# A change to a kernel

A Trainium2 kernel in raw Bass. Each change is traced through the code before it is run; then its result is given, and at the end why.

## The kernel

This version passes the check below. Parts that the changes do not touch are left out, as marked.

~~~python
from contextlib import ExitStack
import concourse.bass as bass
from concourse import mybir
F32 = mybir.dt.float32
BF16 = mybir.dt.bfloat16
I32 = mybir.dt.int32
U32 = mybir.dt.uint32
ALU = mybir.AluOpType
ACT = mybir.ActivationFunctionType
X = mybir.AxisListType.X
P = 128
MAGIC = 1.5 * 2.0 ** 23
# ... lines 13 to 20 left out
):
    B, S, D = x.shape
    C = ctx_in.shape[1]
    H = w1.shape[0]
    E = Wg.shape[1]
    DC, HC = D // P, H // P
    NT = B * S // P
    TB = S // P
    G = 4
    GB = TB // G
    NG = NT // G
    DV = D + C
    K = 2
    SLOTS = B * S * K
    TILES = (SLOTS + E * (P - 1)) // P
    U = 3
    TURN = 2 * U
    assert D == 256 and S == 1024 and H == 1024 and TILES % U == 0 and TB == GB * G
    EW = 2 * DC * H + 2 * HC * D
# ... lines 40 to 45 stand in the diff
    out_tiles = out.rearrange("b (t p) d -> p (b t) d", p=P)
    with ExitStack() as stack:
        def sem(name):
            return stack.enter_context(nc.semaphore(name))
        def keep(name, shape, dt=F32):
            return stack.enter_context(nc.sbuf_tensor(name, shape, dt))
        ps = stack.enter_context(nc.psum_tensor("ps", [P, 8, 512], F32))
        def bank(k):
            return ps[:, k, :]
        def bank16(k):
            return ps[:, k, :].bitcast(BF16)
        res = keep("res", [P, NT, D])
        EWS = keep("EWS", [P, E, EW], BF16)
# ... lines 59 to 71 left out
        e2b_s = keep("e2b_s", [E, D])
        zero_col = keep("zero_col", [P, 1])
        def expert_w1(e, part):
            return EWS[:, e, part * DC * H:(part + 1) * DC * H].rearrange("p (c h) -> p c h", c=DC)
        def expert_w2(e, part):
            base = 2 * DC * H + part * HC * D
# ... lines 78 to 86 left out
        def carve(sizes, place=spare):
            at, views = 0, []
            for n in sizes:
                views.append(place[:, at:at + n])
                at += n
            assert at <= place.shape[1]
            return views
        early3 = ExitStack()
        stack.enter_context(early3)
        def sb3(name, shape, dt=F32):
            return early3.enter_context(nc.sbuf_tensor(name, shape, dt))
# ... lines 98 to 107 left out
        def sb12(name, shape, dt=F32):
            return st12.enter_context(nc.sbuf_tensor(name, shape, dt))
# ... lines 110 to 133 left out
        def sb1(name, shape, dt=F32):
            return s1.enter_context(nc.sbuf_tensor(name, shape, dt))
# ... lines 136 to 149 left out
        s1.close()
        y2_v, v2_v, _, g2_v, bb2_v, b1_v = carve([2 * H, 2 * H, NG * G * D + NG * DC * G * P - 4 * H, H, H, H])
# ... lines 152 to 154 left out
        s2 = ExitStack()
        def sb2(name, shape, dt=F32):
            return s2.enter_context(nc.sbuf_tensor(name, shape, dt))
# ... lines 158 to 165 left out
        vmax = sb2("vmax", [P, 2])
        sx2 = sb2("sx2", [P, 2])
        outscale = sb2("outscale", [P, 2])
# ... lines 169 to 176 stand in the diff
        Pr, PT = P_v, PT_v
        ffT = first_v.rearrange("p (g c s) -> p g c s", g=GB, c=DC)
        preT = then_v.rearrange("p (g c s) -> p g c s", g=GB, c=DC)
        split3 = then_v.bitcast(BF16).rearrange("p (g j n) -> p g j n", g=GB, j=G)
        s3 = ExitStack()
        def sb3o(name, shape, dt=F32):
            return s3.enter_context(nc.sbuf_tensor(name, shape, dt))
        VP = sb3o("VP", [P, TB, DV])
        acc = sb3o("acc", [P, B, GB, G, D])
        s2raw = sb3o("s2raw", [P, B, GB, G, C])
        negmax = sb3o("negmax", [P, TB])
        rowsum = sb3o("rowsum", [P, TB])
        rowinv = sb3o("rowinv", [P, TB])
# ... lines 190 to 192 left out
        s3.close()
        early3.close()
        s5 = ExitStack()
        def sb5(name, shape, dt=F32):
            return s5.enter_context(nc.sbuf_tensor(name, shape, dt))
        NTK = NT * K
        weight = sb5("weight", [P, NT, K])
# ... lines 200 to 246 stand in the diff
        both = EWS[:, 0, :].bitcast(F32).rearrange("p (g j k d) -> p g j k d", g=2, j=G, k=K)
        stage_done, waited_alone = sem("stage_done"), sem("waited_alone")
# ... lines 249 to 251 left out
        block_in = [sem("block_in0"), sem("block_in1")]
        block_high, block_split = sem("block_high"), sem("block_split")
# ... lines 254 to 267 left out
        c_scores, c_max, c_exp, c_pT_psum, c_pT, c_att, c_acc = (sem(n) for n in (
            "c_scores", "c_max", "c_exp", "c_pT_psum", "c_pT", "c_att", "c_acc"))
# ... lines 270 to 273 left out
        d_pre, d_hT, d_norm3, d_relu, d_n4, d_hi, d_lo, d_n4T, d_stored = (sem(n) for n in (
            "d_pre", "d_hT", "d_norm3", "d_relu", "d_n4", "d_hi", "d_lo", "d_n4T", "d_stored"))
# ... lines 276 to 278 left out
        r_shift, r_combine, r_cT_psum, r_cT, r_b2, r_b2_in = (sem(n) for n in (
            "r_shift", "r_combine", "r_cT_psum", "r_cT", "r_b2", "r_b2_in"))
# ... lines 281 to 287 left out
        def wait_alone(eng, s, n):
            eng.wait_ge(s, n)
            eng.sem_inc(waited_alone, 1)
# ... lines 291 to 297 stand in the diff
                self.full = [sem(f"{name}_full{k}") for k in range(size)]
                self.read = [sem(f"{name}_read{k}") for k in range(size)]
# ... lines 300 to 305 left out
            def bank(self, *which):
                return bank(self.first + self.use(*which) % self.size)
# ... lines 308 to 312 left out
            def fill(self, eng, *which):
# ... lines 314 to 316 left out
                return self.bank(*which), self.full[n % self.size]
        a_ring = Ring("a_ring", 0, 6, (("hT", 2), ("scores", 1), ("pT", 1), ("att", 2), ("qT", 1)), NG)
        d_ring = Ring("d_ring", 5, 3, (("pT", 1), ("att", 2), ("nT", 2), ("pre", 2), ("ff", 2), ("n4T", 2),
                                       ("logits", 1)), GB)
        def cols(ap, n):
# ... lines 322 to 327 stand in the diff
        def _(sp):
            def vec(dst, src, s):
                sp.dma_start(dst, src.partition_broadcast(P)).then_inc(s, 16)
            def mat(dst, src, s):
                sp.dma_start(dst, src.rearrange("(c p) n -> p c n", p=P)).then_inc(s, 16)
            def group_in(g):
                sp.dma_start(res[:, G * g:G * (g + 1), :], x_tiles[:, G * g:G * (g + 1), :]).then_inc(in_x[g], 16)
            group_in(0)
            sp.dma_start(ctx_s, ctx_in.rearrange("b c d -> c b d")).then_inc(in_first, 16)
# ... lines 337 to 349 left out
            sp.dma_start(bias_rows[0:E * HC, :], e1b.rearrange("e (m p) -> (e m) p", p=P)).then_inc(in_w, 16)
            sp.dma_start(bias_rows[E * HC:E * HC + DC, :], f1b.rearrange("(c p) -> c p", p=P)).then_inc(in_w, 16)
# ... lines 352 to 354 left out
            for dst, src in ((F1_s, F1), (F2_s, F2), (Wg_s, Wg)):
                mat(dst[:], src, in_late)
# ... lines 357 to 363 stand in the diff
                else:
                    f0 = (k - EBLK // 2) * (HC // 2) * P
                    sp.dma_start(stage_in[:, s, :].rearrange("p (m d) -> p m d", m=HC // 2),
# ... lines 367 to 398 stand in the diff
                             choice_rows[g * G * P * K:(g + 1) * G * P * K, :].rearrange(
                                 "(j p k) d -> p j (k d)", p=P, k=K)).then_inc(z_in[g], 16)
            for g in range(2, NT // G):
                sp.wait_ge(z_sum, g - 1)
                sp.dma_start(both[:, g % 2, :, :, :].rearrange("p j k d -> p j (k d)"),
                             choice_rows[g * G * P * K:(g + 1) * G * P * K, :].rearrange(
                                 "(j p k) d -> p j (k d)", p=P, k=K)).then_inc(z_in[g % 2], 16)
            for g in range(NT // G):
                sp.wait_ge(z_sum, g + 1)
                sp.dma_start(out_tiles[:, g * G:(g + 1) * G, :], res[:, g * G:(g + 1) * G, :]).then_inc(z_out, 16)
            sp.wait_ge(z_out, 16 * (NT // G))
        @block.gpsimd
        def _(pool):
# ... lines 412 to 419 left out
            pool.affine_select(out=ident[:], in_=ident[:], compare_op=ALU.not_equal, fill=1.0,
                               base=0, pattern=[[-1, P]], channel_multiplier=1)
            pool.affine_select(out=ident16[:], in_=ident16[:], compare_op=ALU.not_equal, fill=1.0,
                               base=0, pattern=[[-1, P]], channel_multiplier=1)
            pool.affine_select(out=causal[:], in_=causal[:], compare_op=ALU.is_ge, fill=MASKED,
                               base=0, pattern=[[-1, P]], channel_multiplier=1)
            pool.drain().then_inc(const_made, 1)
            def rsqrt(dst, var, a, c, half, done):
# ... lines 428 to 436 stand in the diff
                rsqrt(rstd[:, g, :], moments[:, g, :, 1], a, c, minus_half[:], a_rstd)
            def a_add_b2(g):
                pool.wait_ge(a_centred, g + 1)
                r = res[:, G * g:G * (g + 1), :]
# ... lines 441 to 447 left out
            for n, w_s in enumerate((w1_s, w2_s)):
# ... lines 449 to 459 left out
            stage_end(pool, END_1)
# ... lines 461 to 463 left out
            def stage2_tile(t, u, following, e, k):
                wait_alone(pool, f_scaled, t + 1)
# ... lines 466 to 472 stand in the diff
                for k in range(EBLK):
                    stage2_tile(EBLK * e + k, k % 2, True, e, k)
            for k in range(EBLK):
# ... lines 476 to 481 stand in the diff
            def d_rsqrt(b, g, n):
                pool.wait_ge(d_moments[g], 4 * b + n + 1)
                rsqrt(rstd[:, GB + g, :], moments[:, GB + g, :, 1], 1.0, L1_EPS if n < 3 else LN_EPS,
                      minus_half[:], d_rstd[g])
# ... lines 486 to 489 left out
            for b in range(B + 1):
                if b < B:
                    for g in range(GB):
# ... lines 493 to 508 stand in the diff
            pool.iota(iota_e[:], pattern=[[1, E]], base=0, channel_multiplier=0,
                      allow_small_or_imprecise_dtypes=True)
            pool.iota(iota_p[:], pattern=[[1, P]], base=0, channel_multiplier=0,
# ... lines 512 to 518 stand in the diff
            pool.drain()
# ... lines 520 to 529 stand in the diff
                    out=rows_in[:, u, :], out_offset=None, in_=split_rows,
                    in_offset=bass.IndirectOffsetOnAxis(ap=src_now[:, u:u + 1], axis=0)).then_inc(m_rows[u], 16)
            def scatter(j, u, before):
                wait_alone(pool, m_y, j + 1)
                if before is not None:
                    wait_alone(pool, m_out[(u - 1) % U], before)
# ... lines 536 to 542 left out
            with pool.Fori(0, TILES // U - 2) as i:
# ... lines 544 to 546 left out
            for j in range(TILES - 2 * U + 1, TILES):
                if j + U < TILES:
                    gather(j + U, j % U)
                scatter(j, j % U, 16 * ((j - 1) // U + 1))
            for u in range(U):
                pool.wait_ge(m_out[u], 16 * (TILES // U))
# ... lines 553 to 560 stand in the diff
                3: lambda at: (act.activation(tqT[:].rearrange("p b c k -> p (b c k)"), at[:, 0:DC * B * C], ACT.Copy),),
                4: lambda at: (act.activation(w_sum, at[:, 0:2], ACT.Copy),),
                9: lambda at: (act.activation(expert_b1[:], at[:, 0:E * HC], ACT.Copy),
                               act.activation(f1b_s[:], at[:, E * HC:E * HC + DC], ACT.Copy)),
                10: lambda at: (act.activation(K2T.rearrange("p c k -> p (c k)"), at[:, 0:DC * B * C], ACT.Copy),),
                11: lambda at: (act.activation(V2[:].rearrange("p b d -> p (b d)"), at[0:C, :], ACT.Copy),),
                12: lambda at: (act.activation(M1[:].rearrange("p c d -> p (c d)"), at, ACT.Copy),),
                13: lambda at: (act.activation(A2.rearrange("p c k -> p (c k)"), at[:, 0:DC * B * C], ACT.Copy,
                                               scale=float(C) ** -0.5),),
            }
            def su_copy(n):
                act.wait_ge(su_psum, n + 1)
                at = bank(6 + n % 2)
                if n in su_to:
                    su_to[n](at)
                elif n in SU_TRANSPOSED:
                    act.activation(raw[SU_TRANSPOSED[n] + "T"].rearrange("p c d -> p (c d)"), at, ACT.Copy)
                elif n == 14:
                    for b in range(B):
                        act.activation(WVA[:, b, :, D:DV], at[:, 0:DC * B * C].rearrange(
                            "p (c b k) -> p c b k", c=DC, b=B)[:, :, b, :], ACT.Copy)
                        act.activation(WVA[:, b, :, 0:D], raw["Wv1"], ACT.Copy)
                elif n < 17:
                    act.activation(T1[:, n - 15, :], bank16(6 + n % 2), ACT.Copy)
                else:
                    m = 4 * (n - 17)
                    act.activation(T2[:, m:m + 4, :].rearrange("p m d -> p (m d)"), bank16(6 + n % 2), ACT.Copy)
# ... lines 588 to 618 left out
            for g in range(NG):
                act.wait_ge(a_total, g + 1)
                for h in range(2):
                    a_ring.wait(act, 0, g, "att", h)
                    for j in (2 * h, 2 * h + 1):
                        last = act.activation(h1[:, g, j, :],
                                              a_ring.bank(0, g, "att", h)[:, (j % 2) * D:(j % 2 + 1) * D],
# ... lines 626 to 630 left out
            for n, (w_s, t_s) in enumerate(((w1_s, t1_s), (w2_s, t2_s))):
# ... lines 632 to 638 left out
            stage_end(act, END_1)
            def gelu(t, u):
                act.wait_ge(f_hidden, t + 1)
                act.activation(y2[:, u, :], ps[:, 2 * u:2 * u + 2, :].rearrange("p a n -> p (a n)"),
# ... lines 643 to 648 left out
            def stage2_tile(t, u, ahead, e, k):
                if ahead >= 2:
                    square(t + 2, u)
# ... lines 652 to 658 stand in the diff
            gelu(1, 1)
            square(0, 0)
# ... lines 661 to 663 left out
            with act.Fori(0, NT // EBLK - 1) as e:
                for k in range(EBLK):
                    stage2_tile(EBLK * e + k, k % 2, 3, e, k)
            for k in range(EBLK):
                t = NT - EBLK + k
                stage2_tile(t, k % 2, NT - 1 - t, NT // EBLK - 1, k)
            stage_end(act, END_2)
            def c_copy_nT(b, g):
                act.wait_ge(c_nT_psum, GB * b + g + 1)
                for c in range(DC):
                    last = act.activation(nT[:, c, g * 512:(g + 1) * 512], bank(DC * g + c), ACT.Copy)
                last.then_inc(c_nT, 1)
            def c_copy_qm(b, k):
                o, g = k % DC, k // DC
                act.wait_ge(c_qm_psum, DC * GB * b + k + 1)
                act.activation(QmT[:, o, g * 512:(g + 1) * 512], bank((4 + k) % 5), ACT.Copy,
                               scale=float(S) ** -0.5).then_inc(c_qm, 1)
            def c_copy_vp(b, i):
                act.wait_ge(c_vp_psum, TB * b + i + 1)
                act.activation(VP[:, i, :], bank((8 + i) % 5)[:, 0:DV], ACT.Copy).then_inc(c_vp, 1)
            def c_tile(b, i):
                L = (i + 1) * P
                act.wait_ge(c_max, TB * b + i + 1)
                if i:
                    act.wait_ge(c_pT_psum, TB * b + i)
                act.activation(Pr[:, 0:L], ps[:, 0:2, :].rearrange("p a n -> p (a n)")[:, 0:L], ACT.Exp,
                               bias=negmax[:, i:i + 1], accum_out=rowsum[:, i:i + 1]).then_inc(c_exp, 1)
                act.wait_ge(c_pT_psum, TB * b + i + 1)
                act.activation(PT[:, 0:L], ps[:, 2:4, :].rearrange("p a n -> p (a n)")[:, 0:L],
                               ACT.Copy).then_inc(c_pT, 1)
# ... lines 694 to 706 left out
            def d_copy_nT(b, g):
                d_copy(b, g, "nT", lambda c: ffT[:, g, c, :], DC, d_nT)
            def d_copy_pre(b, g):
                if b:
                    act.wait_ge(d_stored, 16 * GB * b)
# ... lines 712 to 714 left out
            def d_relu_norm3(b, g):
                act.wait_ge(d_norm3, GB * b + g + 1)
                act.activation(acc[:, b, g, :, :], acc[:, b, g, :, :], ACT.Relu).then_inc(d_relu, 1)
            def d_high(b, g):
                act.wait_ge(d_n4, GB * b + g + 1)
                act.activation(split3[:, g, :, 0:D], acc[:, b, g, :, :], ACT.Copy).then_inc(d_hi, 1)
            for b in range(B):
# ... lines 722 to 734 left out
                c_copy_qm(b, 3)
                for i in range(TB):
# ... lines 737 to 743 stand in the diff
                    if i < 2:
                        d_copy_nT(y, i)
                    elif i == 2:
                        d_copy_pre(y, 0)
                    elif i == 3:
                        d_copy_pre(y, 1)
                    elif i == 5:
                        d_relu_norm3(y, 0)
                    elif i == 6:
                        d_relu_norm3(y, 1)
                    elif i == 7:
                        d_high(y, 0)
                        d_high(y, 1)
# ... lines 757 to 772 stand in the diff
                    last = act.activation(hid[:, v, m * P:(m + 1) * P],
                                          bank(2 + 2 * v + m // 4)[:, (m % 4) * P:(m % 4 + 1) * P],
# ... lines 775 to 779 left out
            with act.Fori(0, TILES // TURN) as i:
                for q in range(TURN):
                    hidden(TURN * i + q, q % 2, expert_of(TURN * i + q))
            for j in range(TILES // TURN * TURN, TILES):
                hidden(j, j % 2, expert_of(j))
            stage_end(act, END_5)
        @block.vector
        def _(dve):
# ... lines 788 to 799 left out
            def res_tile(g):
                return lambda j: res[:, G * g + j, :]
# ... lines 802 to 866 left out
            stage_end(dve, END_1)
# ... lines 868 to 872 left out
            def finish(t, u):
                dve.wait_ge(f_y, t + 1)
                r = res[:, bass.ds(t, 1), :].rearrange("p o d -> p (o d)")
                dve.scalar_tensor_tensor(r, bank(6 + u)[:, 0:D], outscale[:, u:u + 1], r, ALU.mult, ALU.add)
# ... lines 877 to 887 left out
            def hidden_row(t, u, ahead, reused, before):
                if ahead >= 1:
                    start_row(t + 1, 1 - u, ahead - 1)
                v = v2[:, u, :]
                dve.drain()
                dve.wait_ge(f_rstd, t + 1)
# ... lines 894 to 899 stand in the diff
                dve.tensor_scalar(vmax[:, u:u + 1], vmax[:, u:u + 1], 1e-5, 1.0 / 127.0, ALU.max, ALU.mult)
                dve.drain()
                dve.reciprocal(sx2[:, u:u + 1], vmax[:, u:u + 1])
                dve.tensor_scalar(outscale[:, u:u + 1], vmax[:, u:u + 1], wscale[:, 1:2], gates[:, 2:3],
# ... lines 904 to 911 stand in the diff
            dve.drain()
# ... lines 913 to 923 stand in the diff
            def c_moments_of(b, g):
                group_moments(lambda j: res[:, TB * b + G * g + j, :], g, c_moments)
            def c_normalise(b, g):
                dve.wait_ge(c_rstd, GB * b + g + 1)
                normalise(lambda j: n3[:, G * g + j, :], lambda j: res[:, TB * b + G * g + j, :], g)
                dve.drain().then_inc(c_n, 1)
            def c_attended(b, i):
                g, j = i // G, i % G
                dve.wait_ge(c_att, TB * b + i + 1)
                dve.reciprocal(rowinv[:, i:i + 1], rowsum[:, i:i + 1])
                dve.drain()
                o = bank(4)
                dve.scalar_tensor_tensor(acc[:, b, g, j, :], o[:, 0:D], rowinv[:, i:i + 1], n3[:, i, :],
                                         ALU.mult, ALU.add)
                dve.tensor_scalar(s2raw[:, b, g, j, :], o[:, D:DV], rowinv[:, i:i + 1], None, ALU.mult
                                  ).then_inc(c_acc, 1)
            def c_tile(b, i):
                L = (i + 1) * P
                dve.wait_ge(c_scores, TB * b + i + 1)
                dve.tensor_reduce(negmax[:, i:i + 1], ps[:, 0:2, :].rearrange("p a n -> p (a n)")[:, 0:L],
# ... lines 944 to 946 left out
            def d_shift_scores(b, g):
# ... lines 948 to 950 left out
                dve.tensor_tensor(s2raw[:, b, g, :, :], s2raw[:, b, g, :, :], cols(top3[:, g, :], C),
# ... lines 952 to 1012 left out
            def d_low(b, g):
                dve.wait_ge(d_hi, GB * b + g + 1)
                dve.tensor_tensor(split3[:, g, :, D:2 * D], acc[:, b, g, :, :], split3[:, g, :, 0:D],
                                  ALU.subtract).then_inc(d_lo, 1)
# ... lines 1017 to 1074 left out
            dve.tensor_tensor(pe_exp[:], logits[:], cols(gsum[:], E), ALU.subtract).then_inc(r_shift, 1)
# ... lines 1076 to 1093 left out
            dve.tensor_tensor(count[:], onehot[:, :, 0, :], onehot[:, :, 1, :], ALU.add).then_inc(r_count, 1)
# ... lines 1095 to 1100 left out
            dve.tensor_tensor(combine[:], picked[:, :, 0, :], picked[:, :, 1, :], ALU.add).then_inc(r_combine, 1)
# ... lines 1102 to 1120 left out
            while shift < E:
                dve.tensor_copy(eend[:, 1 - a2, 0:shift], eend[:, a2, 0:shift])
                dve.tensor_tensor(eend[:, 1 - a2, shift:E], eend[:, a2, shift:E], eend[:, a2, 0:E - shift], ALU.add)
                dve.drain()
                a2, shift = 1 - a2, 2 * shift
            ends = eend[:, a2, :]
            dve.tensor_tensor(ended[:], cols(iota_j[:], E), ends.unsqueeze(1).to_broadcast([P, TILES, E]),
                              ALU.is_ge)
            dve.tensor_tensor(etiles[:], ends, etiles[:], ALU.subtract)
            dve.drain()
            dve.tensor_reduce(tile_expert_f[:], ended[:], X, ALU.add)
            dve.tensor_tensor(prefix[:], upto, count_total(ps, NT, E), ALU.subtract)
            dve.drain()
            dve.tensor_scalar(tile_expert[:], tile_expert_f[:], E - 1.0, None, ALU.min)
            dve.tensor_tensor(prefix[:], bank(0)[:, 0:NT * E].rearrange("p (t e) -> p t e", t=NT), prefix[:],
                              ALU.add)
            dve.drain().then_inc(r_expert, 1)
            dve.scalar_tensor_tensor(prefix[:], etiles[:].unsqueeze(1).to_broadcast([P, NT, E]), float(P),
                                     prefix[:], ALU.mult, ALU.add)
            dve.drain()
            dve.tensor_tensor(picked[:], onehot[:], prefix[:].unsqueeze(2).to_broadcast([P, NT, K, E]), ALU.mult)
            dve.drain()
            dve.tensor_reduce(place[:], picked[:], X, ALU.add)
            dve.drain()
            dve.tensor_scalar(place_hi[:], place[:], 1.0 / P, -0.5 + 0.5 / P, ALU.mult, ALU.add)
            dve.drain()
            dve.tensor_scalar(place_hi[:], place_hi[:], MAGIC, -MAGIC, ALU.add, ALU.add)
            dve.drain()
            dve.scalar_tensor_tensor(place_lo[:], place_hi[:], -float(P), place[:], ALU.mult, ALU.add)
            hi_flat = place_hi[:].rearrange("p t k -> p (t k)")
# ... lines 1151 to 1159 stand in the diff
                    dve.wait_ge(r_hot_used, q - 1)
                dve.tensor_tensor(hot_lo[:, q % 2, :, :], iota_p[:].unsqueeze(1).to_broadcast([P, 8, P]),
                                  cols(lo_flat[:, 8 * q:8 * q + 8], P), ALU.is_equal).then_inc(r_hot, 1)
# ... lines 1163 to 1168 stand in the diff
            dve.tensor_tensor(dst_f[:], dst_f[:], code[:], ALU.add)
            dve.tensor_scalar(src_f[:], src_f[:], MAGIC, -MAGIC, ALU.add, ALU.add)
            dve.drain()
# ... lines 1172 to 1189 stand in the diff
                                bank16(6 * (j[1] % 2))[:, 0:4 * P]).then_inc(m_xT, 1)
            def name_rows(j):
                dve.tensor_copy(src_now[:, j[1] % U:j[1] % U + 1], src_row[:, bass.ds(j[0], 1)]).then_inc(m_src, 1)
            def split_hidden(j):
# ... lines 1194 to 1197 left out
                dve.tensor_copy(hi, hid[:, v, :])
                dve.drain()
                dve.tensor_tensor(lo, hid[:, v, :], hi, ALU.subtract).then_inc(m_hid16, 1)
            def take_y(j, stored):
# ... lines 1202 to 1204 left out
                    dve.wait_ge(m_out[u], 16 * stored)
                dve.tensor_copy(dst_now[:, u:u + 1], dst_row[:, bass.ds(j[0], 1)])
# ... lines 1207 to 1212 stand in the diff
                if j:
                    take_y((j - 1, j - 1), (j - 1) // U or None)
# ... lines 1215 to 1217 left out
            with dve.Fori(1, TILES // TURN - 1) as i:
# ... lines 1219 to 1224 left out
            for j in range((TILES // TURN - 1) * TURN, TILES):
                take_y((j - 1, j - 1), (j - 1) // U)
                if j + 2 < TILES:
                    take_xT((j + 2, j + 2))
                if j + U < TILES:
                    name_rows((j + U, j + U))
                split_hidden((j, j))
            take_y((TILES - 1, TILES - 1), (TILES - 1) // U)
            stage_end(dve, END_5)
            for g in range(NT // G):
                dve.wait_ge(z_in[g % 2], 16 * (g // 2 + 1))
                for k in range(K):
                    for j in range(G):
                        t = G * g + j
                        dve.scalar_tensor_tensor(res[:, t, :], both[:, g % 2, j, k, :], weight[:, t, k:k + 1],
                                                 res[:, t, :], ALU.mult, ALU.add)
# ... lines 1241 to 1243 left out
        def _(pe):
# ... lines 1245 to 1415 left out
            def c_queries(b, g):
                pe.wait_ge(c_nT, GB * b + g + 1)
                if b and g == 0:
                    pe.wait_ge(c_acc, TB * b)
# ... lines 1420 to 1422 left out
            def c_values(b, i):
                if 1 <= i <= 4:
                    pe.wait_ge(c_qm, DC * GB * b + i)
                elif i > 4:
                    pe.wait_ge(c_vp, TB * b + i - 4)
# ... lines 1428 to 1441 left out
            def c_tile(b, i):
                pe.wait_ge(c_exp, TB * b + i + 1)
# ... lines 1444 to 1449 left out
                pe.wait_ge(c_pT, TB * b + i + 1)
                if i:
                    pe.wait_ge(c_acc, TB * b + i)
# ... lines 1453 to 1502 left out
            for b in range(B):
# ... lines 1504 to 1517 left out
                pe.wait_ge(c_vp, TB * (b + 1))
                c_score(b, 0)
                for i in range(TB):
# ... lines 1521 to 1525 left out
                    elif i == 2:
                        d_first(y, 0)
                        d_first(y, 1)
                    elif i == 3:
                        d_second(y, 0)
                    elif i == 4:
# ... lines 1532 to 1537 left out
            for part in (d_probsT, d_attention, d_norm2T, d_first, d_second, d_norm4T, d_gate_logits):
                for g in range(GB):
                    part(B - 1, g)
            stage_end(pe, END_3)
            pe.wait_ge(r_const, 1)
            pe.wait_ge(r_count, 1)
            flat_count = count[:].rearrange("p t e -> p (t e)")
            pe.matmul(bank(0)[:, 0:NT * E], strictly_lower[:], flat_count, start=True, stop=True)
            pe.matmul(bank(1)[:, 0:NT * E], ones5[:], flat_count, start=True, stop=True).then_inc(r_prefix, 1)
            pe.wait_ge(r_combine, 1)
# ... lines 1548 to 1571 stand in the diff
                for n in range(2 * DC):
                    last = pe.transpose(bank16(6 * (j[1] % 2))[:, n * P:(n + 1) * P],
# ... lines 1574 to 1577 left out
            def first_product(j, e):
# ... lines 1579 to 1581 left out
                for m in range(HC):
                    dst = bank(2 + 2 * v + m // 4)[:, (m % 4) * P:(m % 4 + 1) * P]
                    terms = [(w(c, m), xT[:, u, a, c, :]) for c in range(DC) for w, a in ((hi, 0), (hi, 1), (lo, 0))]
                    for n, (lhsT, rhs) in enumerate(terms):
                        last = pe.matmul(dst, lhsT, rhs, start=(n == 0), stop=(n == len(terms) - 1))
                last.then_inc(m_hid_psum, 1)
            def second_product(j, e):
# ... lines 1589 to 1592 left out
                for n, (lhsT, rhs) in enumerate(terms):
                    last = pe.matmul(bank(1)[:, 0:D], lhsT, rhs, start=(n == 0), stop=(n == len(terms) - 1))
                last.then_inc(m_y_psum, 1)
            def step(j0, q, turn, e_now):
                e_next = expert_of((j0 + 1, q + 1))
                if turn is not None:
                    tile_in((j0 + 2, q + 2), turn)
                first_product((j0 + 1, q + 1), e_next)
# ... lines 1601 to 1606 stand in the diff
            with pe.Fori(0, TILES // TURN) as i:
                e = expert_of((TURN * i, 0))
                for q in range(TURN):
                    e = step(TURN * i + q, q, 2 * i + (q + 2) // U, e)
            rest = TILES // TURN * TURN
            e = expert_of((rest, rest))
            for j in range(rest, TILES - 1):
                e = step(j, j, (j + 2) // U if j + 2 < TILES else None, e)
            second_product((TILES - 1, TILES - 1), e)
            stage_end(pe, END_5)
def count_total(ps, NT, E):
    return ps[:, 1, 0:NT * E].rearrange("p (t e) -> p t e", t=NT)
# ... lines 1619 to 1621 left out
def expert_w1_at(EWS, e, part, DC, H):
    flat = EWS[:].rearrange("p e n -> p (e n)")
    return lambda c, m: flat[:, bass.ds(e * EWS.shape[2] + part * DC * H + c * H + m * P, P)]
def expert_w2_at(EWS, e, part, DC, H, HC, D):
    flat = EWS[:].rearrange("p e n -> p (e n)")
    return lambda m: flat[:, bass.ds(e * EWS.shape[2] + 2 * DC * H + part * HC * D + m * D, D)]
# ... lines 1628 to 1644 left out
    for i, (shape, dtype) in enumerate(_OUTS):
# ... lines 1646 to 1651 left out
~~~

## The check

Each version is built for the chip and then run in the instruction-level simulator with its race detector on. The run must end, and the outputs must be finite and agree with the reference within bounds. A version can fail by a data race, a semaphore race, a deadlock, NaN or inf, wrong values, a read of memory that it has not written, or a refusal by the build. The simulator fills memory that was never written with NaN and refuses most reads of bytes that still belong to an earlier tile. The race detector takes semaphore waits and drains, with what follows from them, as order. Queue order serves between TensorE's matmuls and transposes, except in the row-tile case below; on another engine it does not order a compute instruction's write after an earlier compute instruction's read, whatever the distance. It also counts as data races, when nothing orders them, two engines on one PSUM bank and 32-partition quadrant, reads included; two matmuls from different row tiles of one tiling mode into one bank and quadrant; and two Pool instructions in which different Q7 cores both read or both write the same 16 partitions, the cores being counted from each operand's start partition. A wait on an engine's compute instruction covers its earlier compute instructions. Most reads of SBUF or PSUM bytes last written under another tensor's name are refused, padding included.

## Change 1, to the kernel above

~~~diff
--- before.py
+++ after.py
@@ -40,6 +40,7 @@
     BLK = 1024
     EBLK = EW // 2 // BLK
     EARLY = 5
+    ORDER = list(range(EARLY)) + list(range(EARLY + 1, E)) + [EARLY]
     split_rows = nc.dram_tensor("split_rows", (B * S, 2 * D), BF16, kind="Internal").ap()
     choice_rows = nc.dram_tensor("choice_rows", (SLOTS + P, D), F32, kind="Internal").ap()
     x_tiles = x.rearrange("b (t p) d -> p (b t) d", p=P)
@@ -169,8 +170,9 @@
         square_out = sb2("square_out", [P, 2, H], BF16)
         s2.close()
         st12.close()
-        nT_v, QmT_v, n_v, P_v, PT_v, first_v, then_v = carve(
-            [DC * S, DC * S, TB * D, S, S, GB * DC * G * P, GB * DC * G * P])
+        first_v, then_v, nT_v, QmT_v, n_v, P_v, PT_v = carve(
+            [GB * DC * G * P, GB * DC * G * P, DC * S, DC * S, TB * D, S, S])
+        assert 2 * GB * DC * G * P <= EW // 2
         nT = nT_v.rearrange("p (c s) -> p c s", c=DC)
         QmT = QmT_v.rearrange("p (c s) -> p c s", c=DC)
         n3 = n_v.rearrange("p (t d) -> p t d", t=TB)
@@ -200,47 +202,45 @@
         src_row = sb5("src_row", [P, TILES], I32)
         dst_row = sb5("dst_row", [P, TILES], I32)
         tile_expert = sb5("tile_expert", [P, TILES], I32)
-        s4 = ExitStack()
-        def sb4(name, shape, dt=F32):
-            return s4.enter_context(nc.sbuf_tensor(name, shape, dt))
-        pe_exp = sb4("pe_exp", [P, NT, E])
-        gsum = sb4("gsum", [P, NT])
-        gtop = sb4("gtop", [P, NT, 8])
-        gidx = sb4("gidx", [P, NT, 8], U32)
-        gidx_f = sb4("gidx_f", [P, NT, K])
-        onehot = sb4("onehot", [P, NT, K, E])
-        count = sb4("count", [P, NT, E])
-        tiles_upto = sb4("tiles_upto", [P, 2, NT, E])
-        denom = sb4("denom", [P, NT])
-        combine = sb4("combine", [P, NT, E])
-        combineT = sb4("combineT", [E, NT, P])
-        strictly_lower = sb4("strictly_lower", [P, P])
-        ones5 = sb4("ones5", [P, P])
-        iota_e = sb4("iota_e", [P, E])
-        iota_p = sb4("iota_p", [P, P])
-        iota_j = sb4("iota_j", [P, TILES])
-        token_code = sb4("token_code", [P, NT, K])
-        etiles = sb4("etiles", [P, E])
-        eend = sb4("eend", [P, 2, E])
-        prefix = sb4("prefix", [P, NT, E])
-        place = sb4("place", [P, NT, K])
-        picked = sb4("picked", [P, NT, K, E])
-        place_hi = sb4("place_hi", [P, NT, K])
-        place_lo = sb4("place_lo", [P, NT, K])
-        hot_lo = sb4("hot_lo", [P, 2, 8, P])
-        hot_hi = sb4("hot_hi", [P, NTK, TILES])
-        code = sb4("code", [P, TILES])
-        pad_row = sb4("pad_row", [P, 1])
-        src_f = sb4("src_f", [P, TILES])
-        dst_f = sb4("dst_f", [P, TILES])
-        ended = sb4("ended", [P, TILES, E])
-        tile_expert_f = sb4("tile_expert_f", [P, TILES])
-        s4.close()
+        pe_exp = sb5("pe_exp", [P, NT, E])
+        gsum = sb5("gsum", [P, NT])
+        gtop = sb5("gtop", [P, NT, 8])
+        gidx = sb5("gidx", [P, NT, 8], U32)
+        gidx_f = sb5("gidx_f", [P, NT, K])
+        onehot = sb5("onehot", [P, NT, K, E])
+        count = sb5("count", [P, NT, E])
+        tiles_upto = sb5("tiles_upto", [P, 2, NT, E])
+        denom = sb5("denom", [P, NT])
+        combine = sb5("combine", [P, NT, E])
+        combineT = sb5("combineT", [E, NT, P])
+        strictly_lower = sb5("strictly_lower", [P, P])
+        ones5 = sb5("ones5", [P, P])
+        iota_e = sb5("iota_e", [P, E])
+        iota_p = sb5("iota_p", [P, P])
+        iota_j = sb5("iota_j", [P, TILES])
+        code_in = sb5("code_in", [P, NT, K])
+        code_tile = sb5("code_tile", [P, NT, K])
+        etiles = sb5("etiles", [P, E])
+        eend = sb5("eend", [P, 2, E])
+        prefix = sb5("prefix", [P, NT, E])
+        place = sb5("place", [P, NT, K])
+        picked = sb5("picked", [P, NT, K, E])
+        place_hi = sb5("place_hi", [P, NT, K])
+        place_lo = sb5("place_lo", [P, NT, K])
+        hot_hi = sb5("hot_hi", [P, NTK, TILES], BF16)
+        coded = sb5("coded", [P, NTK, 2, TILES], BF16)
+        code = sb5("code", [P, TILES])
+        pad_row = sb5("pad_row", [P, 1])
+        src_f = sb5("src_f", [P, TILES])
+        dst_f = sb5("dst_f", [P, TILES])
+        ended = sb5("ended", [P, TILES, E])
+        tile_expert_f = sb5("tile_expert_f", [P, TILES])
         src_now = sb5("src_now", [P, U], I32)
         dst_now = sb5("dst_now", [P, U], I32)
         rows_in = sb5("rows_in", [P, U, 2 * D], BF16)
         xT = sb5("xT", [P, U, 2, DC, P], BF16)
         hid = sb5("hid", [P, 2, HC * P])
+        hot_lo = hid[:, 0, :].bitcast(BF16).rearrange("p (u k n) -> p u k n", u=2, k=8)
         hid16 = sb5("hid16", [P, 2, 2, HC, P], BF16)
         rows_out = sb5("rows_out", [P, U, D])
         s5.close()
@@ -291,7 +291,7 @@
         def stage_end(eng, n):
             eng.drain().then_inc(stage_done, 1)
             wait_alone(eng, stage_done, 5 * n)
-        END_1, END_2, END_3, END_4, END_5 = 1, 2, 3, 4, 5
+        END_1, END_2, END_3, END_5 = 1, 2, 3, 4
         class Ring:
             def __init__(self, name, first, size, steps, groups):
                 self.first, self.size, self.steps, self.groups = first, size, steps, groups
@@ -322,6 +322,8 @@
             return ap.unsqueeze(len(ap.shape)).to_broadcast(list(ap.shape) + [n])
         def rows4(ap):
             return ap.unsqueeze(1).to_broadcast([P, G, ap.shape[-1]])
+        B2_BANKS = (4, 6, 0, 4)
+        LATE = (E - 1 - EARLY) * EBLK
         SU_TRANSPOSED = {1: "W", 5: "Wq1", 6: "Wk1", 7: "Wq2", 8: "Wv1"}
         block = stack.enter_context(nc.Block())
         @block.sync
@@ -357,7 +359,7 @@
             sp.dma_start(e2b_s[:], e2b).then_inc(in_late, 16)
             for dst, src in ((f2b_s, f2b), (gamma_s, gamma), (beta_s, beta), (bg_s, bg)):
                 vec(dst[:], src, in_late)
-            def load_block(e, k):
+            def load_block(n, e, k):
                 s = k % 2
                 if k < EBLK // 2:
                     sp.dma_start(stage_in[:, s, :], E1[e, k * P:(k + 1) * P, :]).then_inc(block_in[s], 16)
@@ -367,32 +369,41 @@
                                  E2[e, f0:f0 + HC // 2 * P, :].rearrange("(m p) d -> p m d", p=P)
                                  ).then_inc(block_in[s], 16)
             sp.wait_ge(su_tern, 2)
-            load_block(0, 0)
-            load_block(0, 1)
+            load_block(0, 0, 0)
+            load_block(0, 0, 1)
             stage_end(sp, END_1)
             for k in range(2, EBLK):
                 sp.wait_ge(block_split, k - 1)
-                load_block(0, k)
+                load_block(0, 0, k)
             with sp.Fori(1, NT // EBLK) as e:
                 for k in range(EBLK):
                     wait_alone(sp, block_split, EBLK * e + k - 1)
-                    load_block(e, k)
+                    load_block(e, e, k)
             stage_end(sp, END_2)
+            def load_next(n, k):
+                sp.wait_ge(block_split, EBLK * n + k - 1)
+                load_block(n, ORDER[n], k)
+            def store_split(b, g):
+                sp.wait_ge(d_lo, GB * b + g + 1)
+                sp.dma_start(split_rows[(TB * b + G * g) * P:(TB * b + G * (g + 1)) * P, :].rearrange(
+                    "(j p) n -> p j n", p=P), split3[:, g, :, :]).then_inc(d_stored, 16)
             for k in range(EBLK):
-                sp.wait_ge(block_split, EBLK * (EARLY - 1) + k - 1)
-                load_block(EARLY - 1, k)
+                load_next(EARLY - 1, k)
+            load_next(EARLY, 0)
+            load_next(EARLY, 1)
             for b in range(B):
                 for g in range(GB):
-                    sp.wait_ge(d_lo, GB * b + g + 1)
-                    sp.dma_start(split_rows[(TB * b + G * g) * P:(TB * b + G * (g + 1)) * P, :].rearrange(
-                        "(j p) n -> p j n", p=P), split3[:, g, :, :]).then_inc(d_stored, 16)
+                    store_split(b, g)
+                if b == B - 2:
+                    for n in range(EARLY, E - 1):
+                        for k in range(2 if n == EARLY else 0, EBLK):
+                            load_next(n, k)
+                    load_next(E - 1, 0)
+                    load_next(E - 1, 1)
             sp.wait_ge(d_stored, 16 * GB * B)
             stage_end(sp, END_3)
-            with sp.Fori(EARLY, E) as e:
-                for k in range(EBLK):
-                    wait_alone(sp, block_split, EBLK * e + k - 1)
-                    load_block(e, k)
-            stage_end(sp, END_4)
+            for k in range(2, EBLK):
+                load_next(E - 1, k)
             stage_end(sp, END_5)
             for g in range(2):
                 sp.dma_start(both[:, g, :, :, :].rearrange("p j k d -> p j (k d)"),
@@ -428,9 +439,9 @@
                 pool.tensor_scalar(dst, var, a, c, ALU.mult, ALU.add)
                 pool.drain()
                 pool.tensor_tensor(dst, dst, half, ALU.pow).then_inc(done, 1)
-            def split_block(e, k):
+            def split_block(n, e, k):
                 hi, lo = block_parts(e, k)
-                pool.wait_ge(block_high, EBLK * e + k + 1)
+                pool.wait_ge(block_high, EBLK * n + k + 1)
                 pool.tensor_tensor(lo, stage_in[:, k % 2, :], hi, ALU.subtract).then_inc(block_split, 1)
             def a_rsqrt(g, a, c, n):
                 pool.wait_ge(a_moments, NG * n + g + 1)
@@ -466,7 +477,7 @@
                 pool.tensor_scalar(q2[:, u, :], v2[:, u, :], -MAGIC, 1.0, ALU.add, ALU.mult).then_inc(f_q, 1)
                 if following:
                     hidden_rstd(t + 2, u)
-                split_block(e, k)
+                split_block(e, e, k)
             hidden_rstd(0, 0)
             hidden_rstd(1, 1)
             with pool.Fori(0, NT // EBLK - 1) as e:
@@ -476,6 +487,10 @@
                 t = NT - EBLK + k
                 stage2_tile(t, k % 2, t + 2 < NT, NT // EBLK - 1, k)
             stage_end(pool, END_2)
+            def split_late(first, end):
+                for at in range(first, end):
+                    n = EARLY + at // EBLK
+                    split_block(n, ORDER[n], at % EBLK)
             def c_rsqrt(b, g):
                 pool.wait_ge(c_moments, GB * b + g + 1)
                 rsqrt(rstd[:, g, :], moments[:, g, :, 1], 1.0, LN_EPS, minus_half[:], c_rstd)
@@ -493,16 +508,27 @@
                         c_rsqrt(b, g)
                 if b == 0:
                     for k in range(EBLK):
-                        split_block(EARLY - 1, k)
+                        split_block(EARLY - 1, EARLY - 1, k)
                 else:
-                    for n in range(2):
-                        for g in range(GB):
-                            d_rsqrt(b - 1, g, n)
+                    last_turn = b == B
+                    for g in range(GB):
+                        d_rsqrt(b - 1, g, 0)
+                    if last_turn:
+                        split_late(0, 2)
+                    d_rsqrt(b - 1, 0, 1)
+                    if last_turn:
+                        split_late(2, 4)
+                    d_rsqrt(b - 1, 1, 1)
+                    if last_turn:
+                        split_late(4, 5)
                     for g in range(GB):
                         add_bias(b - 1, g)
+                    if last_turn:
+                        split_late(5, 7)
                     for n in range(2, 4):
                         for g in range(GB):
                             d_rsqrt(b - 1, g, n)
+            split_late(7, LATE)
             stage_end(pool, END_3)
             pool.memset(strictly_lower[:], 1.0)
             pool.memset(ones5[:], 1.0)
@@ -512,7 +538,9 @@
                       allow_small_or_imprecise_dtypes=True)
             pool.iota(iota_j[:], pattern=[[1, TILES]], base=0, channel_multiplier=0,
                       allow_small_or_imprecise_dtypes=True)
-            pool.iota(token_code[:], pattern=[[K * P, NT], [1, K]], base=1, channel_multiplier=K,
+            pool.iota(code_in[:], pattern=[[0, NT], [1, K]], base=1, channel_multiplier=K,
+                      allow_small_or_imprecise_dtypes=True)
+            pool.iota(code_tile[:], pattern=[[K * P, NT], [0, K]], base=0, channel_multiplier=0,
                       allow_small_or_imprecise_dtypes=True)
             pool.iota(pad_row[:], pattern=[[0, 1]], base=SLOTS + 1, channel_multiplier=1,
                       allow_small_or_imprecise_dtypes=True)
@@ -520,10 +548,8 @@
             pool.affine_select(out=strictly_lower[:], in_=strictly_lower[:], compare_op=ALU.is_gt, fill=0.0,
                                base=0, pattern=[[1, P]], channel_multiplier=-1)
             pool.drain().then_inc(r_const, 1)
-            with pool.Fori(EARLY, E) as e:
-                for k in range(EBLK):
-                    split_block(e, k)
-            stage_end(pool, END_4)
+            for k in range(EBLK):
+                split_block(E - 1, ORDER[E - 1], k)
             def gather(j, u):
                 wait_alone(pool, m_src, j + 1)
                 pool.indirect_dma_start(
@@ -553,8 +579,8 @@
             stage_end(pool, END_5)
         @block.scalar
         def _(act):
-            def high_block(e, k):
-                act.wait_ge(block_in[k % 2], 16 * ((EBLK // 2) * e + k // 2 + 1))
+            def high_block(n, e, k):
+                act.wait_ge(block_in[k % 2], 16 * ((EBLK // 2) * n + k // 2 + 1))
                 act.activation(block_parts(e, k)[0], stage_in[:, k % 2, :], ACT.Copy).then_inc(block_high, 1)
             su_to = {
                 0: lambda at: (act.activation(ctxT.rearrange("p c b k -> p (c b k)"), at[:, 0:DC * B * C], ACT.Copy),),
@@ -652,7 +678,7 @@
                 act.wait_ge(f_qT_psum, t + 1)
                 act.activation(q2T[:, u, :, :].rearrange("p m n -> p (m n)"), bank16(4 + u),
                                ACT.Copy).then_inc(f_qT, 1)
-                high_block(e, k)
+                high_block(e, e, k)
                 if ahead >= 3:
                     gelu(t + 3, 1 - u)
             gelu(0, 0)
@@ -737,7 +763,7 @@
                     c_copy_vp(b, i)
                 for i in range(TB):
                     if y < 0 and i % 2:
-                        high_block(EARLY - 1, i // 2)
+                        high_block(EARLY - 1, EARLY - 1, i // 2)
                     c_tile(b, i)
                     if y < 0:
                         continue
@@ -757,16 +783,28 @@
                 if y >= 0:
                     d_copy_n4T(y, 0)
                     d_copy_n4T(y, 1)
+            def high_late(first, end):
+                for at in range(first, end):
+                    n = EARLY + at // EBLK
+                    high_block(n, ORDER[n], at % EBLK)
             for part in (d_exponential, d_copy_pT, d_copy_nT, d_copy_pre, d_relu_norm3, d_high, d_copy_n4T):
+                if part == d_copy_nT:
+                    act.wait_ge(c_acc, TB * B)
+                    high_late(0, 6)
+                elif part == d_relu_norm3:
+                    high_late(6, LATE)
                 for g in range(GB):
                     part(B - 1, g)
             stage_end(act, END_3)
             act.wait_ge(r_shift, 1)
             act.activation(pe_exp[:], pe_exp[:], ACT.Exp).then_inc(r_exp, 1)
-            with act.Fori(EARLY, E) as e:
-                for k in range(EBLK):
-                    high_block(e, k)
-            stage_end(act, END_4)
+            act.wait_ge(r_cT_psum, 1)
+            for n in range(NT // 4):
+                last = act.activation(combineT[:, 4 * n:4 * n + 4, :].rearrange("e t p -> e (t p)"),
+                                      ps[0:E, 4 + n, :], ACT.Copy)
+            last.then_inc(r_cT, 1)
+            for k in range(EBLK):
+                high_block(E - 1, ORDER[E - 1], k)
             def hidden(j, v, e):
                 act.wait_ge(m_hid_psum, j + 1)
                 for m in range(HC):
@@ -894,6 +932,8 @@
                 dve.scalar_tensor_tensor(v, v, rstd2[:, u:u + 1], ln2_b_s, ALU.mult, ALU.add)
                 if ahead >= 1:
                     centre(t + 1, 1 - u, reused)
+                if before:
+                    finish(t - 2, u)
                 dve.drain()
                 dve.tensor_reduce(vmax[:, u:u + 1], v, X, ALU.max, apply_absolute_value=True)
                 dve.drain()
@@ -904,8 +944,6 @@
                                   ALU.mult, ALU.mult)
                 dve.drain()
                 dve.tensor_scalar(v, v, sx2[:, u:u + 1], MAGIC, ALU.mult, ALU.add).then_inc(f_scaled, 1)
-                if before:
-                    finish(t - 1, 1 - u)
             make_diag(0, 0)
             make_diag(1, 1)
             start_row(0, 0, 2)
@@ -913,11 +951,13 @@
             centre(0, 0, False)
             dve.drain()
             hidden_row(0, 0, 3, False, False)
-            with dve.Fori(0, (NT - G) // 2) as i:
+            hidden_row(1, 1, 3, True, False)
+            with dve.Fori(1, (NT - G) // 2) as i:
+                hidden_row(2 * i, 0, 3, True, True)
                 hidden_row(2 * i + 1, 1, 3, True, True)
-                hidden_row(2 * i + 2, 0, 3, True, True)
-            for t in range(NT - G + 1, NT):
+            for t in range(NT - G, NT):
                 hidden_row(t, t % 2, NT - 1 - t, True, True)
+            finish(NT - 2, 0)
             finish(NT - 1, 1)
             stage_end(dve, END_2)
             dve.wait_ge(in_late, 16 * 8)
@@ -1151,9 +1191,9 @@
             dve.tensor_tensor(hot_hi[:], iota_j[:].unsqueeze(1).to_broadcast([P, NTK, TILES]),
                               cols(hi_flat, TILES), ALU.is_equal)
             dve.drain()
-            dve.tensor_tensor(hot_hi[:], hot_hi[:], cols(token_code[:].rearrange("p t k -> p (t k)"), TILES),
-                              ALU.mult)
-            dve.drain()
+            for a, part in enumerate((code_in, code_tile)):
+                dve.tensor_tensor(coded[:, :, a, :], hot_hi[:], cols(part[:].rearrange("p t k -> p (t k)"), TILES),
+                                  ALU.mult)
             lo_flat = place_lo[:].rearrange("p t k -> p (t k)")
             for q in range(NTK // 8):
                 if q >= 2:
@@ -1163,6 +1203,8 @@
             dve.wait_ge(r_code, 1)
             dve.tensor_copy(code[:], bank(2)[:, 0:TILES])
             dve.drain()
+            dve.tensor_tensor(code[:], bank(2)[:, TILES:2 * TILES], code[:], ALU.add)
+            dve.drain()
             dve.tensor_scalar(dst_f[:], code[:], 0.0, pad_row[:, 0:1], ALU.is_equal, ALU.mult)
             dve.tensor_scalar(src_f[:], code[:], 0.5, -0.75, ALU.mult, ALU.add)
             dve.drain()
@@ -1172,18 +1214,6 @@
             dve.tensor_scalar(dst_row[:], dst_f[:], -1.0, None, ALU.add)
             dve.tensor_scalar(src_row[:], src_f[:], 0.0, None, ALU.max)
             dve.drain()
-            dve.wait_ge(r_cT_psum, 1)
-            for t in range(NT):
-                dve.tensor_copy(combineT[:, t, :], ps[0:E, 4 + t // 4, (t % 4) * P:(t % 4 + 1) * P])
-            dve.drain().then_inc(r_cT, 1)
-            for n in range(NT // 4):
-                dve.wait_ge(r_b2, n + 1)
-                for h in range(2):
-                    t = 4 * n + 2 * h
-                    r = res[:, t:t + 2, :].rearrange("p j d -> p (j d)")
-                    last = dve.tensor_tensor(r, bank(2 * (n % 2) + h), r, ALU.add)
-                last.then_inc(r_b2_in, 1)
-            stage_end(dve, END_4)
             def take_xT(j):
                 dve.wait_ge(m_xT_psum, j[0] + 1)
                 dve.tensor_copy(xT[:, j[1] % U, :, :, :].rearrange("p a c n -> p (a c n)"),
@@ -1207,6 +1237,13 @@
                 dve.tensor_copy(rows_out[:, u, :], bank(1)[:, 0:D]).then_inc(m_y, 1)
             for j in range(U):
                 name_rows((j, j))
+            for n in range(NT // 4):
+                dve.wait_ge(r_b2, n + 1)
+                for h in range(2):
+                    t = 4 * n + 2 * h
+                    r = res[:, t:t + 2, :].rearrange("p j d -> p (j d)")
+                    last = dve.tensor_tensor(r, bank(B2_BANKS[n] + h), r, ALU.add)
+                last.then_inc(r_b2_in, 1)
             take_xT((0, 0))
             take_xT((1, 1))
             for j in range(TURN):
@@ -1548,24 +1585,27 @@
             for t in range(NT):
                 last = pe.transpose(ps[0:E, 4 + t // 4, (t % 4) * P:(t % 4 + 1) * P], combine[:, t, :], ident[:])
             last.then_inc(r_cT_psum, 1)
+            pe.wait_ge(r_cT, 1)
+            def second_biases(n):
+                for j in range(4):
+                    last = pe.matmul(bank(B2_BANKS[n] + j // 2)[:, (j % 2) * D:(j % 2 + 1) * D],
+                                     combineT[:, 4 * n + j, :], e2b_s[:], start=True, stop=True)
+                last.then_inc(r_b2, 1)
+            second_biases(0)
+            second_biases(1)
             for q in range(NTK // 8):
                 pe.wait_ge(r_hot, q + 1)
                 for k in range(8):
                     n = 8 * q + k
-                    last = pe.matmul(bank(2)[:, 0:TILES], hot_lo[:, q % 2, k, :], hot_hi[:, n, :],
+                    last = pe.matmul(bank(2)[:, 0:2 * TILES], hot_lo[:, q % 2, k, :],
+                                     coded[:, n, :, :].rearrange("p a j -> p (a j)"),
                                      start=(n == 0), stop=(n == NTK - 1))
                 last.then_inc(r_hot_used, 1)
                 if q == NTK // 8 - 1:
                     pe.drain().then_inc(r_code, 1)
-            pe.wait_ge(r_cT, 1)
-            for n in range(NT // 4):
-                if n >= 2:
-                    pe.wait_ge(r_b2_in, n - 1)
-                for j in range(4):
-                    last = pe.matmul(bank(2 * (n % 2) + j // 2)[:, (j % 2) * D:(j % 2 + 1) * D],
-                                     combineT[:, 4 * n + j, :], e2b_s[:], start=True, stop=True)
-                last.then_inc(r_b2, 1)
-            stage_end(pe, END_4)
+            second_biases(2)
+            pe.wait_ge(r_b2_in, 1)
+            second_biases(3)
             def tile_in(j, turn):
                 u = j[1] % U
                 pe.wait_ge(m_rows[u], 16 * (turn + 1))
@@ -1601,6 +1641,7 @@
                 second_product((j0, q), e_now)
                 return e_next
             pe.wait_ge(r_expert, 1)
+            pe.wait_ge(r_b2_in, 4)
             tile_in((0, 0), 0)
             tile_in((1, 1), 0)
             first_product((0, 0), expert_of((0, 0)))
~~~

### Trace

1. Hunks in order.
- `ORDER`: the order in which experts are loaded, with expert `EARLY` last.
- Stage-3 `carve`: `first_v`, `then_v` move to the front of `spare`; new assert.
- `s4` is merged into `s5`; `code_in`, `code_tile`, `coded` (bf16) are new; `hot_hi` becomes bf16; `hot_lo` is a bf16 view of `hid[:, 0, :]`.
- `END_4` goes; `END_5` = 4.
- `B2_BANKS`, `LATE`.
- SP: `load_block(n, e, k)`; late loads move into stage 3.
- Pool: `split_block(n, e, k)`, `split_late`, two iotas, last expert split in stage 4.
- ACT: `high_late`, `combineT` copy from banks 4 to 7, last expert's `high_block`.
- DVE: `finish(t - 2, u)`, loop reshaped, `coded`, second `code` add, bias adds after `name_rows`.
- PE: `second_biases`, wider code matmul, `r_b2_in` waits.

2. Constants. EW = 4096 + 4096 = 8192, so EBLK = 4. `B2_BANKS` has four entries, so NT = 16, B = 2, NTK = 32, SLOTS = 4096. `NT // EBLK` = 4 = EARLY − 1 agrees. E is not printed. `split_late(5, 7)` needs LATE ≥ 7, so E ≥ 8. E = 8 gives LATE = 8, ORDER = [0,1,2,3,4,6,7,5], TILES = 39 = 3·13. E = 8 is used below.

3. Does a late block overwrite live stage-3 data? The line defining `spare` and `block_parts` is left out. The assert (4096 ≤ 4096 floats) fits `spare` starting at expert 5. On that reading:
- `first_v`, `then_v` fill expert 5.
- `nT`, `QmT` fill expert 6 (2048 + 2048).
- `n3`, `Pr`, `PT` fill expert 7 (2048 + 1024 + 1024).

ACT's first late write follows `act.wait_ge(c_acc, TB * B)` = 16. The last `c_attended` reads `n3` before incrementing `c_acc`, and follows `c_att`, `c_pT`, `c_exp`, `c_scores`. Every attention access to experts 6 and 7 lies behind that wait. Pool's `lo` writes follow through `block_high`. Expert 5 is written only after END_3, which also covers SP's `d_stored` wait on `split3`.

4. Block counts. Load (n, k) waits for `block_split` ≥ 4n + k − 1.
- (5,0) waits 19 and (5,1) waits 20, the splits of expert 4.
- (6,3) waits 26. (7,0) waits 27 and (7,1) waits 28 = 20 + LATE, reached by `split_late(7, LATE)`.
- ACT's high (5,0) waits `block_in[0]` ≥ 16·11: the eleventh load on slot 0. The twelfth needs split 21, which follows high 21, so only one DMA per slot is in flight.
- After END_3, (7,2) waits 29 and (7,3) waits 30, supplied by Pool after `r_const`.

5. Can the last turn deadlock? `store_split(0, g)` needs `d_lo` of batch 0. ACT issues `d_high(0, ·)` inside the attention loop of b = 1, before `high_late`, so SP reaches the late loads. ACT then blocks in `high_late(0, 6)` before `d_copy_nT(1, ·)`.
- High at index a needs load a, which needs split a − 2. Highs 0 to 5 need splits 0 to 3.
- Pool order: `d_rsqrt` n=0 for both groups, splits 0–1, `d_rsqrt(1,0,1)`, splits 2–3, `d_rsqrt(1,1,1)`, split 4, `add_bias`, splits 5–6, n=2,3, split 7.
- The d-ring order is pT, att, nT, pre, ff, n4T, logits, and the PE part is `d_norm2T`. The nT transpose therefore comes after the second norm, so norms n = 0 and 1 do not need `d_copy_nT`. The DVE lines 952–1012 that would confirm this are left out.
- `add_bias` waits on unprinted conditions. Split 6 needs high 6, which ACT issues after `d_copy_pre` and before `d_relu_norm3`. High 6 needs split 4 and high 7 needs split 5, both after at most `add_bias`. `d_copy_pre(1, ·)` waits `d_stored` ≥ 32, given before the late loads.
- `d_norm3` needs `d_rsqrt` n=2, after split 6, after high 6. ACT's high 7 waits on split 5, which precedes these on Pool.

No cycle shows unless `add_bias` needs `d_relu`, and its place ahead of norm 3 speaks against that.

6. `finish(t - 2, u)`. Rows: 0, 1, then i = 1..5 gives 2..11, then 12..15. Finishes 0..13 come in the rows, with 14 and 15 after. Parity u is right. `finish` reads `outscale[:, u]`, which is followed by `dve.drain()` before row t rewrites it. The write from row t − 2 lies behind the drains of row t − 1. PE's reuse of bank 6 + u in tile t must follow finish(t − 2). finish(t − 2) is still issued before `f_scaled` of row t, which PE needs for tile t. `f_y` for t − 2 needs only earlier rows.

7. Space. Stage-4 buffers now add about 45 KiB to stage 5's 20 KiB per partition, beside `res` 16 KiB and `EWS` 128 KiB. `stage_in` and the kept tensors are left out, so the total cannot be formed. This is a build risk.

8. Codes. `code_in` runs from 1 to 256, exact in bf16. `code_tile` = 256·t, exact. Their sum equals the old `token_code`. Both matmul operands are bf16, with N = 78 ≤ 512. The add has one PSUM input. The drain after `coded` is gone, but the `hot_lo` write that follows increments `r_hot`, covering the earlier DVE writes. `hot_lo` holds 2048 bf16 = 2·8·128, written under `hid`'s name. ACT's later `hid` write follows `m_hid_psum`, which follows the code matmuls on PE.

9. Banks 4–7. ACT reads them after `r_cT_psum`. PE rewrites them after `r_cT`. `second_biases(3)` into banks 4 and 5 waits `r_b2_in` ≥ 1. `r_cT_psum` and `r_cT` are each incremented once.

10. `second_biases(2)` into banks 0 and 1 lost its `r_b2_in` wait. DVE read these banks for `prefix`. PE has waited `r_hot` ≥ 4, a later DVE instruction, so the reads are ordered.

11. Removed END_4: what did it order?
- Bank 2: DVE reads `code` there, and `first_product` writes banks 2–3. `pe.wait_ge(r_b2_in, 4)` comes later in DVE order and closes it, along with banks 0, 1, 4–6 for `tile_in` and the products.
- `split_rows`: covered by END_3.
- Expert 5's weights: `tile_in` waits `m_rows`, the gather DMA that Pool issues after the four `split_block` calls. Is the last split complete before that DMA? Issue order alone does not say so. The gather waits only on `m_src`, with no drain on Pool and no PE wait on `block_split` in the printed lines. Splits k = 0, 1 are seen by SP only, and k = 2, 3 by nobody before PE reads `expert_w1_at(EWS, e, …)` for a tile of expert 5. `wait_alone` runs a wait and a `sem_inc`, sequencer instructions. The Trainium skill's "PSUM — Partial Sum Buffer" page says these wait only for dispatch of earlier work, not completion. Lines 1574–1581 and 1589–1592, holding `expert_of` and PE's waits, are left out and untouched by the diff. They did not need such a wait while END_4 stood.
- ACT's `hi` writes: `m_hid_psum` flows from PE to ACT. DVE's `split_hidden` follows ACT's `hidden(0)`, after the highs, so PE's later products are ordered after `hi`.
- The `lo` writes: later Pool work in the loop is only DMAs and waits. Whether a DMA's completion counts as covering earlier Pool engine instructions is open; the check says a wait on an engine's compute instruction covers its earlier compute instructions. Read literally, `m_rows` closes it.

12. Weighing. No printed line gives a certain fault. The riskiest access is PE's read of expert 5's `lo` half, closed by `pe.wait_ge(m_rows[u], …)` under the check's covering rule. A race there ranks first among possible faults, and space second. A pass is forecast by a narrow margin.

Verdict before the run: it passes the check (chance of passing: 52 in 100).

### Result

The version failed with a data race.

~~~text
RaceCondition: Single-core race (core 0)
READ(EWS) without proper synchronization with prior op WRITE(EWS) which is Pool instruction #174, but this READ is only synchronized with Pool instructions through #173.
Prior Instruction I-555 :  PL TensorTensor wait:S[block_high]>=31 out=[dt.bfloat16@EWS_set+47104:[[65536, 128], [1, 1024]]] in=[dt.float32@stage_in_set:[[2048, 128], [1, 1024]], dt.bfloat16@EWS_set+45056:[[65536, 128], [1, 1024]]] op=AluOpType.subtract  update:S[block_split]++1
Current Instruction I-6494 :  PE Matmult out=[dt.float32@ps_set+512:[[4096, 128], [1, 256]]] in=[dt.bfloat16@EWS_set:R[PE_tmp_6492][[65536, 128], [1, 256]], dt.bfloat16@hid16_set+2048:[[4096, 128], [1, 128]]] start_tensor_calc=False stop_tensor_calc=False tile_size=(128, 128) tile_position=(0, 0) 
  F
~~~

## Trying a fix

Step 11 found the fault, then wrongly let `m_rows` close it: Pool #174 is its split k = 2 (`block_high` >= 31, `EWS` offset 47104, expert 5), unseen by PE. PE must wait for all `EBLK * E` splits before any product; one wait covers k = 3 too.

~~~diff
--- before.py
+++ after.py
@@ -1643,4 +1643,5 @@
             pe.wait_ge(r_expert, 1)
             pe.wait_ge(r_b2_in, 4)
+            pe.wait_ge(block_split, EBLK * E)
             tile_in((0, 0), 0)
             tile_in((1, 1), 0)
~~~

With E = 8 the count is 32, reached exactly by the last split. That wait orders every `lo` write before PE's products and, through `block_high`, every `hi` write. No cycle appears: the last splits need SP's loads and ACT's highs, which need only PE work issued earlier. No later increment can race with the wait. The failing read already lay deep in the tile loop, so a hidden second fault is less likely, though the final combination remains untested. Chance of passing: 88 in 100.

The patched version passed the check.

The run confirms that PE's wait at count 32 cures the race; it was not run on a chip. The change stays whole. "before any product" is wider than the need: k = 2, 3 hold only expert 5's second weights, so only that expert's second products need it. No other place needing a mend shows in the printed lines.

## Why change 1 failed

In the passing kernel `stage_end(pool, END_4)` drained Pool before PE's products. The run bears out that a gather's `m_rows` does not cover Pool's earlier compute write. The Trainium skill's "GPSIMD Engine Reference" agrees: a Q7 core starts its next instruction while others may still be writing. Whether the write could lag on a chip until expert 5's first tile is not shown here.

The trace in hindsight. Step 11 found the access ("k = 2, 3 by nobody"), called DMA coverage open, then ended: "Read literally, `m_rows` closes it." Step 12 forecast a pass on that. The unchecked assumption was that `m_rows` marks completion of a Pool engine instruction. The printed gather attaches `.then_inc(m_rows[u], 16)` to a DMA, waits only on `m_src`, and has no printed `pool.drain()` between it and the splits. In the failing version no printed wait reaches `block_split` 31 or 32.

Step 11's "Splits k = 0, 1 are seen by SP only" is false: SP's wait passes on through `block_in` to ACT, DVE and PE. The read that raced is one of `second_product` (bank 1, `hid16`) on the second weights, not the `expert_w1_at` read that step 11 names for k = 2, 3.

Step 7 miscounted. With E = 8, the moved buffers total about 26 KiB, not 45, and stage 5's own about 26 KiB, not 20. The space risk, ranked second, did not arise; the patched version keeps the same allocations.

To carry over. When a stage barrier with a drain is removed, list each producer's last accesses and find, for each later access by another engine that conflicts, a wait that covers them, directly or through another engine: a wait on that instruction's count, on a later compute instruction of the same engine, or on a drain. The completion of a DMA issued later from Pool does not by itself show that Pool's earlier compute writes have finished.
